# A change to a kernel

A Trainium2 kernel in raw Bass. Each change is traced through the code before it is run; then its result is given, and at the end why.

## The inputs

From the reference program:

~~~python
kernel_name = 'mk_gnn_resnorm_d4_gnn_r64_9af2a5'
~~~

The reference program's inputs, by name, type and shape:

~~~text
x: float32 [10000, 512]
src: int32 [2500]
dst: int32 [2500]
edge_attr_20: float32 [2500, 20]
edge_attr_4: float32 [2500, 4]
edge_attr_64: float32 [2500, 64]
edge_weight: float32 [2500]
L0_gnn_W1: float32 [1088, 512]
L0_gnn_b1: float32 [512]
L0_gnn_W2: float32 [512, 512]
L0_gnn_b2: float32 [512]
L0_gnn_W3: float32 [1024, 512]
L0_gnn_b3: float32 [512]
L0_gnn_W4: float32 [512, 512]
L0_gnn_b4: float32 [512]
L0_gnn_gamma: float32 [512]
L0_gnn_beta: float32 [512]
L1_gnn_W_l: float32 [512, 512]
L1_gnn_b_l: float32 [512]
L1_gnn_W_r: float32 [512, 512]
L1_gnn_gamma: float32 [512]
L1_gnn_beta: float32 [512]
L2_gnn_w_in2f_s: float32 [128, 32]
L2_gnn_w_in2f_v: float32 [128, 32]
L2_gnn_W1: float32 [20, 32]
L2_gnn_b1: float32 [32]
L2_gnn_W2: float32 [32, 192]
L2_gnn_b2: float32 [192]
L2_gnn_w_f2o1_s: float32 [64, 128]
L2_gnn_w_f2o1_v: float32 [64, 128]
L2_gnn_w_f2o2_s: float32 [128, 128]
L2_gnn_w_f2o2_v: float32 [128, 128]
L3_gnn_W: float32 [512, 1536]
~~~

## The kernel

This version passes the check below. Parts that the changes do not touch are left out, as marked.

~~~python
from contextlib import ExitStack, contextmanager
import numpy as np
import concourse.bass as bass
from concourse import mybir
F32 = mybir.dt.float32
I32 = mybir.dt.int32
ALU = mybir.AluOpType
ACT = mybir.ActivationFunctionType
AX_X = mybir.AxisListType.X
P = 128
N = 10000
D = 512
KB = D // P
E = 2500
EDGE_TILES = -(-E // P)
LAST_START = E - P
OVERLAP = (EDGE_TILES - 1) * P - LAST_START
ROWS = 10240
NODE_TILES = ROWS // P
# ... lines 20 to 23 left out
F = 32
B = 128
HEADS = 8
HD = D // HEADS
ATT = D + HEADS
LN_EPS = 1e-5
# ... lines 30 to 33 left out
def at_rows(index_column):
    return bass.IndirectOffsetOnAxis(ap=index_column, axis=0)
# ... lines 36 to 71 left out
        block = ctx.enter_context(nc.Block())
# ... lines 73 to 218 left out
        bias = sb("bias", [P, 2, KB])
        attrT = sb("attrT", [EDGE64, EDGE_TILES * P])
        x_in = sb("x_in", [P, 2, 2, D])
# ... lines 222 to 228 left out
        p_T = [ps(f"p_T{i}", [P, D]) for i in range(2)]
# ... lines 230 to 234 left out
        turned, turned_out = sem("turned"), sem("turned_out")
# ... lines 236 to 250 left out
        block = ctx.enter_context(nc.Block())
# ... lines 252 to 269 left out
            def gather(t):
                if t >= 2:
                    pool.wait_ge(turned, 2 * (t - 1))
                for s in range(2):
                    pool.indirect_dma_start(
                        x_in[:, t % 2, s, :], None, k.x[:, :],
                        at_rows(k.index[:, s, t:t + 1])).then_inc(gathered[t % 2], 16)
# ... lines 277 to 308 left out
            def turn(t):
                pe.wait_ge(gathered[t % 2], 32 * (t // 2 + 1))
                for s in range(2):
                    if 2 * t + s >= 2:
                        pe.wait_ge(turned_out, 2 * t + s - 1)
                    for c in range(KB):
                        last = pe.transpose(p_T[s][:, c * P:(c + 1) * P], x_in[:, t % 2, s, c * P:(c + 1) * P],
                                            k.ident[:, :])
                    last.then_inc(turned, 1)
# ... lines 318 to 366 left out
            def turn_out(t):
                for s in range(2):
                    g = t // GROUP
                    act.wait_ge(turned, 2 * t + s + 1)
                    if g >= 2:
                        act.wait_ge(pre, chunk[0, g - 2, GROUP - 1] + 1)
                    nc.scalar.activation(xT[:, g % 2, s, :, (t % GROUP) * P:(t % GROUP + 1) * P],
                                         p_T[s][:, :].rearrange("p (c e) -> p c e", c=KB), ACT.Copy
                                         ).then_inc(turned_out, 1)
# ... lines 376 to 434 left out
def phase(nc, prefix):
    sems = []
    with ExitStack() as ctx:
        def sem(name):
            sems.append(nc.alloc_semaphore(prefix + name))
            return sems[-1]
        yield (lambda name, shape, dt=F32: ctx.enter_context(nc.sbuf_tensor(prefix + name, shape, dt)),
               lambda name, shape: ctx.enter_context(nc.psum_tensor(prefix + name, shape, F32)), sem)
    nc.clear_and_free_semaphores(sems)
    nc.all_engine_barrier()
def row_scale(pool, k, var, mean, tmp, rstd, shift, done, base, norms=1):
    factor, add = (1.0, LN_EPS) if norms == 1 else (1.0 + LN_EPS + LN_EPS ** 2, LN_EPS ** 3)
    nc = k.nc
    pool.sem_inc(k.passed_pool, 1)
    nc.gpsimd.tensor_scalar(tmp, var, factor, add, ALU.mult, ALU.add).then_inc(done, 1)
    pool.wait_ge(done, base + 1)
    nc.gpsimd.tensor_tensor(rstd, tmp, k.minus_half[:, 0:1], ALU.pow).then_inc(done, 1)
    pool.wait_ge(done, base + 2)
    pool.sem_inc(k.passed_pool, 1)
    nc.gpsimd.tensor_scalar(shift, mean, rstd, -1.0, ALU.mult, ALU.mult).then_inc(done, 1)
def dense_phase(nc, k):
    with phase(nc, "d_") as (sb, ps, sem), ExitStack() as ctx:
        two = lambda name, shape=(P, D): [sb(f"{name}{i}", list(shape)) for i in range(2)]
        xT, x, z, h, den, rec, u, uT = (two("xT", (P, KB, P)), two("x"), two("z"), two("h"),
                                        two("den"), two("rec"), two("u"), two("uT", (P, KB, P)))
        xb, y, yn, yg, xbeta, zz, x1, x1T, p_row, p_sq = (
            two("xb"), two("y"), two("yn"), two("yg"), two("xbeta"), two("zz"), two("x1"),
            two("x1T", (P, KB, P)), two("p"), two("psq"))
        stats, mv, small = two("stats", (P, 2, 6)), two("mv", (P, 2, 2)), two("small", (P, 2, 4))
# ... lines 464 to 466 left out
        xT_in, x_in, z_in, x1_out, p_out = ([sem(f"{n}{i}") for i in range(2)]
                                            for n in ("xT_in", "x_in", "z_in", "x1_out", "p_out"))
        h_pre, h_done, exp_done, den_done, rec_done, step_done, u_done, u_turned, uT_done = (
            sem(n) for n in ("h_pre", "h_done", "exp", "den", "rec", "step", "u", "u_turned", "uT"))
        o_done, xb_done, y_done, st_done, mv_done, sc_done, yn_done, xbeta_done, yg_done, zz_done = (
            sem(n) for n in ("o", "xb", "y", "st", "mv", "sc", "yn", "xbeta", "yg", "zz"))
# ... lines 473 to 475 left out
        DEPTH, PEELED = 5, 8
        def run(eng, stages):
            def turn(i, par):
                for lag, f in stages:
                    if not isinstance(i, int) or 0 <= i - lag < NODE_TILES:
                        f(i - lag, (par - lag) % 2)
            for i in range(PEELED):
                turn(i, i % 2)
            with eng.Fori(PEELED, NODE_TILES - 2, 2) as i:
                turn(i, 0)
                turn(i + 1, 1)
            for i in range(NODE_TILES - 2, NODE_TILES + DEPTH):
                turn(i, i % 2)
        def landed(i, par):
            return 16 * (i // 2 + 1) if isinstance(i, int) else (i + (2 - par)) * 8
        def rows(table, i):
            return table[bass.ds(i * P, P), :]
        block = ctx.enter_context(nc.Block())
# ... lines 494 to 496 left out
            def load(i, b):
                if not isinstance(i, int) or i >= 2:
                    sp.wait_ge(h_pre, i - 1)
                sp.dma_start(xT[b][:, :, :], k.xT[bass.ds(i * P, P), :].rearrange("p (c n) -> p c n", c=KB)
                             ).then_inc(xT_in[b], 16)
                if not isinstance(i, int) or i >= 2:
                    sp.wait_ge(h_done, i - 1)
                sp.dma_start(z[b][:, :], rows(k.sum0, i)).then_inc(z_in[b], 16)
# ... lines 505 to 530 left out
            def first(i):
                return isinstance(i, int) and i < 2
# ... lines 533 to 562 left out
        def _(act):
# ... lines 564 to 570 left out
            def normalise_y(i, b):
# ... lines 572 to 574 left out
                nc.scalar.activation(yn[b][:, :], y[b][:, :], ACT.Identity, bias=small[b][:, 0, 2:3],
                                     scale=small[b][:, 0, 1:2]).then_inc(yn_done, 1)
# ... lines 577 to 591 left out
            def normalise_x1(i, b):
# ... lines 593 to 596 left out
                nc.scalar.activation(x1[b][:, :], zz[b][:, :], ACT.Identity, bias=small[b][:, 1, 2:3],
                                     scale=small[b][:, 1, 1:2]).then_inc(x1_done, 1)
# ... lines 599 to 608 left out
        def _(dve):
            first = lambda i: isinstance(i, int) and i < 2
# ... lines 611 to 667 left out
        def _(pool):
            first = lambda i: isinstance(i, int) and i < 2
# ... lines 670 to 703 left out
def aggregate_phase(nc, k):
    with phase(nc, "a_") as (sb, ps, sem), ExitStack() as ctx:
# ... lines 706 to 712 left out
        p_T, p_A, p_S = ([ps(f"p_{n}{i}", [P, D]) for i in range(2)] for n in "TAS")
        p_sum, p_sq = ps("p_sum", [P, D]), ps("p_sq", [P, D])
        x_in, new_in = [sem(f"x_in{i}") for i in range(4)], [sem(f"new_in{i}") for i in range(4)]
        old_in, w_in, turned, turned_out, a_done, a_out, s_done, s_out, scattered = (
# ... lines 717 to 719 left out
        block = ctx.enter_context(nc.Block())
        @block.sync
        def _(sp):
            sp.dma_start(wl[:, :, :], k.L1_Wl.rearrange("(c p) n -> p c n", p=P)).then_inc(w_in, 16)
            for out, r in ((gamma, k.L1_gamma), (beta, k.L1_beta), (bl, k.L1_bl)):
                sp.dma_start(out[:, :], r.rearrange("(a n) -> a n", a=1).to_broadcast([P, D])).then_inc(w_in, 16)
# ... lines 726 to 752 left out
        def _(pe):
            def turn(t):
                pe.wait_ge(x_in[t % 4], 16 * (t // 4 + 1))
                if t >= 2:
                    pe.wait_ge(turned_out, t - 1)
                for c in range(KB):
                    last = nc.tensor.transpose(p_T[t % 2][:, c * P:(c + 1) * P],
                                               k.src_rows_sb[:, t, c * P:(c + 1) * P], k.ident[:, :])
                last.then_inc(turned, 1)
# ... lines 762 to 769 left out
            for t in range(EDGE_TILES):
# ... lines 771 to 775 left out
                for c in range(KB):
                    last = nc.tensor.matmul(p_A[t % 2][:, :], xT[t % 2][:, c, :], wl[:, c, :],
# ... lines 778 to 784 left out
            for t in range(EDGE_TILES):
                pe.wait_ge(share_done, t + 1)
                pe.wait_ge(both_done, 2 * t + 2)
                last = t == EDGE_TILES - 1
# ... lines 789 to 792 left out
        def _(act):
            def turn_out(t):
                act.wait_ge(turned, t + 1)
                if t >= 2:
                    act.wait_ge(a_done, t - 1)
                nc.scalar.activation(xT[t % 2][:, :, :], p_T[t % 2][:, :].rearrange("p (c n) -> p c n", c=KB),
                                     ACT.Copy).then_inc(turned_out, 1)
            def sum_out(t):
# ... lines 801 to 803 left out
                nc.scalar.activation(tile_sum[t % 2][:, :], p_S[t % 2][:, :], ACT.Copy).then_inc(s_out, 1)
# ... lines 805 to 817 left out
        def _(dve):
            for t in range(EDGE_TILES):
# ... lines 820 to 826 left out
                nc.vector.tensor_tensor(both[t % 2][:, :], k.dst_rows_sb[:, t, :], old[:, t, :], ALU.add
# ... lines 828 to 832 left out
                nc.vector.tensor_tensor(both[t % 2][:, :], both[t % 2][:, :], old[:, t, :], ALU.mult
# ... lines 834 to 841 left out
            step(nc.vector.tensor_scalar(mean[:, :], p_sum[:, :], 1.0 / N, None, ALU.mult))
            step(nc.vector.tensor_tensor(tmp[:, :], mean[:, :], mean[:, :], ALU.mult))
            step(nc.vector.scalar_tensor_tensor(out=var[:, :], in0=p_sq[:, :], scalar=1.0 / N, in1=tmp[:, :],
                                                op0=ALU.mult, op1=ALU.subtract))
            step(nc.vector.tensor_scalar(var[:, :], var[:, :], 0.0, LN_EPS, ALU.max, ALU.add))
            dve.wait_ge(power_done, 2)
            step(nc.vector.tensor_tensor(k.bn_scale[:, :], tmp[:, :], gamma[:, :], ALU.mult))
            step(nc.vector.tensor_tensor(mean[:, :], mean[:, :], bl[:, :], ALU.add))
# ... lines 850 to 941 stand in the diff
        ws, wv = sb("ws", [P, F]), sb("wv", [P, F])
        other = [sb(f"other{i}", [P, D]) for i in range(4)]
        a, y, featT = ([sb(f"{n}{i}", [P, D]) for i in range(2)] for n in ("a", "y", "featT"))
        stats, mv, small = ([sb(f"{n}{i}", [P, w]) for i in range(2)] for n, w in (("stats", 6), ("mv", 2), ("small", 4)))
        edge, part, tile_sum = ([sb(f"{n}{i}", [P, w]) for i in range(2)]
                                for n, w in (("edge", 8 * F), ("part", 3 * F), ("tile_sum", 8 * F)))
        p_T, p_F, p_S = ([ps(f"p_{n}{i}", [P, D]) for i in range(2)] for n in "TFS")
        w_in = sem("w_in")
        other_in = [sem(f"other_in{i}") for i in range(4)]
        scaled, shifted, leaky, y_done, st, mv_done, sc, x2_done = (
            sem(n) for n in ("scaled", "shifted", "leaky", "y", "st", "mv", "sc", "x2"))
        turned, turned_out, feat, s_part, v_part, dot, edge_done, s_done, s_out, scattered = (
            sem(n) for n in ("turned", "turned_out", "feat", "s_part", "v_part", "dot", "edge", "s_done", "s_out", "scat"))
# ... lines 955 to 960 left out
        block = ctx.enter_context(nc.Block())
        @block.sync
        def _(sp):
            sp.dma_start(ws[:, :], k.L2_ws).then_inc(w_in, 16)
            sp.dma_start(wv[:, :], k.L2_wv).then_inc(w_in, 16)
        @block.gpsimd
        def _(pool):
            def gather(u):
                if u >= 4:
                    pool.wait_ge(y_done if u - 4 < T else scaled, u - 3)
                table, side = (k.x1, 1) if u < T else (k.p, 0)
                pool.indirect_dma_start(other[u % 4][:, :], None, table[:, :],
                                        at_rows(k.index[:, side, u % T:u % T + 1])).then_inc(other_in[u % 4], 16)
            def scale(u):
                if u >= T:
                    pool.wait_ge(other_in[u % 4], 16 * (u // 4 + 1))
                if u >= 2:
                    pool.wait_ge(y_done, u - 1)
                nc.gpsimd.tensor_tensor(a[u % 2][:, :], p_of(u), k.bn_scale[:, :], ALU.mult).then_inc(scaled, 1)
            def row(u):
                b = u % 2
                pool.wait_ge(mv_done, u + 1)
                if u >= 2:
                    pool.wait_ge(x2_done, u - 1)
                row_scale(pool, k, mv[b][:, 1:2], mv[b][:, 0:1], small[b][:, 0:1], small[b][:, 1:2],
                          small[b][:, 2:3], sc, 3 * u)
# ... lines 987 to 1005 left out
        def _(dve):
            def norm(u):
# ... lines 1008 to 1052 left out
        def _(act):
            def x2_row(u):
                b = u % 2
                act.wait_ge(sc, 3 * u + 3)
                nc.scalar.activation(x2_of(u), y[b][:, :], ACT.Identity, bias=small[b][:, 2:3],
                                     scale=small[b][:, 1:2]).then_inc(x2_done, 1)
            def turn_out(t):
                act.wait_ge(turned, t + 1)
                if t >= 2:
                    act.wait_ge(feat, t - 1)
                nc.scalar.activation(featT[t % 2][:, :], p_T[t % 2][:, :], ACT.Copy).then_inc(turned_out, 1)
            def sum_out(t):
# ... lines 1065 to 1067 left out
                nc.scalar.activation(tile_sum[t % 2][:, :], p_S[t % 2][:, 0:8 * F], ACT.Copy).then_inc(s_out, 1)
# ... lines 1069 to 1076 left out
        def _(pe):
            def turn(t):
                pe.wait_ge(x2_done, t + 1)
                if t >= 2:
                    pe.wait_ge(turned_out, t - 1)
                x2 = k.dst_rows_sb[:, t, :]
                vector = x2[:, B:].rearrange("p (b c) -> p c b", c=3)
                for c in range(4):
                    last = nc.tensor.transpose(p_T[t % 2][:, c * P:(c + 1) * P],
                                               x2[:, 0:B] if c == 0 else vector[:, c - 1, :], k.ident[:, :])
                last.then_inc(turned, 1)
            def features(t):
                pe.wait_ge(turned_out, t + 1)
                if t >= 2:
                    pe.wait_ge(edge_done, t - 1)
                for c in range(4):
                    last = nc.tensor.matmul(p_F[t % 2][:, c * F:(c + 1) * F], featT[t % 2][:, c * P:(c + 1) * P],
                                            (ws if c == 0 else wv)[:, :], start=True, stop=True)
                last.then_inc(feat, 1)
            def tile_sums(t):
# ... lines 1097 to 1101 left out
                nc.tensor.matmul(p_S[t % 2][:, 0:8 * F], k.same_src[:, t, :], edge[t % 2][:, :], start=True, stop=True
                                 ).then_inc(s_done, 1)
            pe.wait_ge(w_in, 32)
            for u in range(T + 3):
                if u < T:
                    turn(u)
                if 1 <= u <= T:
                    features(u - 1)
                if 0 <= u - 2 < T:
# ... lines 1111 to 1120 stand in the diff
        y = [sb(f"y{i}", [P, D]) for i in range(2)]
        stats, mv, small = ([sb(f"{n}{i}", [P, w]) for i in range(2)] for n, w in (("stats", 6), ("mv", 2), ("small", 4)))
# ... lines 1123 to 1129 stand in the diff
        def rows_of(u):
            return (k.src_rows_sb, k.dst_rows_sb)[u % 2][:, u // 2, :]
        block = ctx.enter_context(nc.Block())
        @block.sync
# ... lines 1134 to 1146 stand in the diff
                if u >= 2:
# ... lines 1148 to 1174 stand in the diff
                    nc.tensor.matmul(p_O[b][:, 0:P], w1s[:, :], sumT[b][:, 0, :], start=True, stop=True)
                    nc.tensor.matmul(p_O[b][:, P:D], w1v[:, :], sumT[b][:, 1:4, :].rearrange("k c n -> k (c n)"),
                                     start=True, stop=True).then_inc(first_done, 1)
            def second(n):
                for u in range(BATCH * n, BATCH * (n + 1)):
                    b = u % 2
                    pe.wait_ge(ssp_done, n + 1)
                    if u >= 2:
                        pe.wait_ge(y_done, u - 1)
                    for c in range(4):
# ... lines 1185 to 1190 stand in the diff
                if n:
# ... lines 1192 to 1206 stand in the diff
                        nc.scalar.activation(outT[n % 2][:, u % BATCH, :], p_O[b][:, :], ACT.Copy,
                                             scale=(2 * F) ** -0.5).then_inc(first_out, 1)
                    act.wait_ge(first_out, BATCH * (n + 1))
                    if n:
                        act.wait_ge(ssp_done, n)
                    for out, in_, func, bias, scale in (
# ... lines 1213 to 1215 left out
                        nc.scalar.activation(out, in_, func, bias=bias, scale=scale).then_inc(act_steps, 1)
                        steps += 1
                        act.wait_ge(act_steps, steps)
                if n:
                    for u in range(BATCH * (n - 1), BATCH * n):
                        b = u % 2
# ... lines 1222 to 1227 stand in the diff
                if n < NB:
                    dve.wait_ge(first_out, BATCH * (n + 1))
                    nc.vector.tensor_scalar(pos[:, :, :], outT[n % 2][:, :, 0:B], 0.0, None, ALU.max
# ... lines 1231 to 1233 left out
                    nc.vector.scalar_tensor_tensor(out=outT[n % 2][:, :, 0:B], in0=logs[:, :, :], scalar=-LOG2,
                                                   in1=pos[:, :, :], op0=ALU.add, op1=ALU.add).then_inc(ssp_done, 1)
                    dve.wait_ge(ssp_done, n + 1)
                if n:
                    for u in range(BATCH * (n - 1), BATCH * n):
# ... lines 1239 to 1243 left out
                        nc.vector.scalar_tensor_tensor(out=y[b][:, 0:B], in0=p_R[b][:, 0:B], scalar=inv,
                                                       in1=x2[:, 0:B], op0=ALU.mult, op1=ALU.add).then_inc(y_s, 1)
                        nc.vector.scalar_tensor_tensor(
                            out=y[b][:, B:D].rearrange("p (d c) -> p c d", c=3),
                            in0=p_R[b][:, B:D].rearrange("p (c d) -> p c d", c=3), scalar=inv,
                            in1=x2[:, B:D].rearrange("p (d c) -> p c d", c=3), op0=ALU.mult, op1=ALU.add
                            ).then_inc(y_done, 1)
                        dve.wait_ge(y_s, u + 1)
                        dve.wait_ge(y_done, u + 1)
                        nc.vector.bn_stats(stats[b][:, :], y[b][:, :]).then_inc(st, 1)
                        dve.wait_ge(st, u + 1)
# ... lines 1255 to 1263 stand in the diff
        prod = sb("prod", [P, D])
        diag = sb("diag", [HEADS, HEADS, P])
        away = [sb(f"away{i}", [P, P]) for i in range(2)]
        cand = sb("cand", [P, HEADS, P])
        tile_max, known = ([sb(f"{n}{i}", [P, HEADS]) for i in range(2)] for n in ("tile_max", "known"))
        p_T = [ps(f"p_T{i}", [P, D]) for i in range(2)]
        p_q, p_k, p_w = ps("p_q", [P, D]), ps("p_k", [P, D]), ps("p_w", [HEADS, P])
        p_all = ps("p_all", [P, HEADS, P])
        w_in, known_in, max_gone = sem("w_in"), sem("known_in"), sem("max_gone")
        turned, turned_out, q_done, k_done, q_out, prod_done, aw_done, aw_turned, diag_done, spread = (
            sem(n) for n in ("turned", "turned_out", "q_done", "k_done", "q_out", "prod", "aw", "aw_turned", "diag", "spread"))
        away_done, cand_done, tile_max_done, merged = (sem(n) for n in ("away", "cand", "tile_max", "merged"))
        block = ctx.enter_context(nc.Block())
        @block.sync
# ... lines 1278 to 1283 stand in the diff
            def turn(t):
                for s, rows in enumerate((k.src_rows_sb, k.dst_rows_sb)):
                    if t >= 1:
                        pe.wait_ge(turned_out, 2 * t - 1 + s)
                    for c in range(KB):
                        last = nc.tensor.transpose(p_T[s][:, c * P:(c + 1) * P], rows[:, t, c * P:(c + 1) * P],
                                                   k.ident[:, :])
                    last.then_inc(turned, 1)
            def scores(t):
# ... lines 1293 to 1295 left out
                nc.tensor.transpose(p_w[:, :], k.scores[:, t, :], k.ident[:, :]).then_inc(aw_turned, 1)
            def spread_scores(t):
# ... lines 1298 to 1300 left out
                for half in range(2):
                    hs = slice(half * HEADS // 2, (half + 1) * HEADS // 2)
                    last = nc.tensor.matmul(p_all[:, hs, :], k.ones[0:HEADS, :], diag[:, hs, :], start=True, stop=True)
                last.then_inc(spread, 1)
            turn(0)
            pe.wait_ge(w_in, 32)
            for t in range(T + 1):
                if t < T:
                    pe.wait_ge(turned_out, 2 * t + 2)
                    if t:
                        pe.wait_ge(q_out, t)
                    for c in range(KB):
                        last = nc.tensor.matmul(p_q[:, :], srcT[t % 2][:, c, :], wqk[:, c, 0:D],
                                                start=(c == 0), stop=(c == KB - 1))
                    last.then_inc(q_done, 1)
                if t:
                    scores(t - 1)
                if t < T:
# ... lines 1319 to 1322 left out
                    for c in range(KB):
                        last = nc.tensor.matmul(p_k[:, :], k.dst_rows_sb[:, t, c * P:(c + 1) * P], wqk[:, c, D:2 * D],
                                                start=(c == 0), stop=(c == KB - 1))
                    last.then_inc(k_done, 1)
# ... lines 1327 to 1329 left out
        def _(act):
            def turn_out(t):
                act.wait_ge(turned, 2 * t + 1)
                if t >= 2:
                    act.wait_ge(q_done, t - 1)
                nc.scalar.activation(srcT[t % 2][:, :, :], p_T[0][:, :].rearrange("p (c n) -> p c n", c=KB), ACT.Copy
                                     ).then_inc(turned_out, 1)
                act.wait_ge(turned, 2 * t + 2)
                nc.scalar.activation(k.dst_rows_sb[:, t, :], p_T[1][:, :], ACT.Copy).then_inc(turned_out, 1)
            turn_out(0)
            for t in range(T):
# ... lines 1341 to 1343 left out
                nc.scalar.activation(away[t % 2][:, :], same, ACT.Copy, bias=-BIG, scale=BIG).then_inc(away_done, 1)
                act.wait_ge(q_done, t + 1)
                if t >= 2:
                    act.wait_ge(prod_done, t - 1)
# ... lines 1348 to 1353 stand in the diff
                dve.wait_ge(known_in, 16 * (t + 1))
                nc.vector.tensor_tensor(known[t % 2][:, :], known[t % 2][:, :], tile_max[t % 2][:, :], ALU.max
                                        ).then_inc(merged, 1)
            def tile_maximum(t):
# ... lines 1358 to 1361 left out
                nc.vector.tensor_tensor(cand[:, :, :], p_all[:, :, :],
                                        away[t % 2][:, :].rearrange("p (a e) -> p a e", a=1)
                                        .to_broadcast([P, HEADS, P]), ALU.add).then_inc(cand_done, 1)
# ... lines 1365 to 1369 left out
            for t in range(T + 1):
                if t < T:
# ... lines 1372 to 1375 left out
                    nc.vector.tensor_tensor(prod[:, :], p_k[:, :], q[t % 2][:, :], ALU.mult).then_inc(prod_done, 1)
                    dve.wait_ge(prod_done, t + 1)
                    nc.vector.tensor_reduce(k.scores[:, t, :], prod[:, :].rearrange("p (h f) -> p h f", h=HEADS), AX_X,
                                            ALU.add).then_inc(aw_done, 1)
# ... lines 1380 to 1382 left out
                if t < T:
                    dve.wait_ge(aw_turned, t + 1)
                    if t:
                        dve.wait_ge(spread, t)
                    nc.vector.tensor_tensor(
# ... lines 1388 to 1393 stand in the diff
                if t:
# ... lines 1395 to 1400 stand in the diff
            pool.wait_ge(max_gone, 16 * T)
def values_phase(nc, k):
    with phase(nc, "v_") as (sb, ps, sem), ExitStack() as ctx:
        T = EDGE_TILES
        top = sb("top", [P, T, HEADS])
# ... lines 1406 to 1416 stand in the diff
                if t >= 4:
                    pool.wait_ge(top_in[t % 4], 16 * (t // 4))
# ... lines 1419 to 1429 stand in the diff
            def tile_sums(t):
                pe.wait_ge(both_done, t + 1)
                pe.wait_ge(weights_in, t + 1)
# ... lines 1433 to 1437 left out
            for t in range(T):
                if t >= 2:
                    pe.wait_ge(both_done, t - 1)
                for c in range(KB):
                    last = nc.tensor.matmul(p_v[t % 2][:, :], k.dst_rows_sb[:, t, c * P:(c + 1) * P], k.wv[:, c, :],
                                            start=(c == 0), stop=(c == KB - 1))
                last.then_inc(v_done, 1)
# ... lines 1445 to 1448 left out
        def _(dve):
# ... lines 1450 to 1452 left out
            for t in range(T):
# ... lines 1454 to 1457 left out
                nc.vector.tensor_copy(both[t % 2][:, D:ATT], weight[:, t, :]).then_inc(weights_in, 1)
                nc.vector.tensor_tensor(
                    both[t % 2][:, 0:D].rearrange("p (h f) -> p h f", h=HEADS),
# ... lines 1461 to 1466 stand in the diff
                act.wait_ge(less, t + 1)
                nc.scalar.activation(weight[:, t, :], top[:, t, :], ACT.Exp).then_inc(weighed, 1)
            for t in range(T):
                act.wait_ge(s_done, t + 1)
                if t >= 2:
# ... lines 1472 to 1477 stand in the diff
        sums = [sb(f"sums{i}", [P, ATT]) for i in range(4)]
        inv = [sb(f"inv{i}", [P, HEADS]) for i in range(2)]
        y, out = ([sb(f"{n}{i}", [P, D]) for i in range(2)] for n in ("y", "out"))
        stats, mv, small = ([sb(f"{n}{i}", [P, w]) for i in range(2)] for n, w in (("stats", 6), ("mv", 2), ("small", 4)))
        sums_in = [sem(f"sums_in{i}") for i in range(4)]
        inv_done, att, y_done, st, mv_done, sc, out_done, gone = (
            sem(n) for n in ("inv", "att", "y", "st", "mv", "sc", "out", "gone"))
        block = ctx.enter_context(nc.Block())
        @block.gpsimd
        def _(pool):
            def gather(t):
                if t >= 4:
                    pool.wait_ge(att, t - 3)
                pool.indirect_dma_start(sums[t % 4][:, :], None, k.sum3[:, :], at_rows(k.index[:, 0, t:t + 1])
                                        ).then_inc(sums_in[t % 4], 16)
            for t in range(3):
                gather(t)
            for t in range(T + 2):
                if t + 3 < T:
                    gather(t + 3)
                if t < T:
                    b = t % 2
                    pool.wait_ge(mv_done, t + 1)
                    if t >= 2:
                        pool.wait_ge(out_done, t - 1)
                    row_scale(pool, k, mv[b][:, 1:2], mv[b][:, 0:1], small[b][:, 0:1], small[b][:, 1:2],
                              small[b][:, 2:3], sc, 3 * t)
                if 0 <= t - 1 < T:
                    pool.wait_ge(out_done, t)
                    if t >= 2:
                        pool.wait_ge(gone, 16 * (t - 1))
                    pool.indirect_dma_start(k.out[:, :], at_rows(k.unique[:, 0, t - 1:t]), out[(t - 1) % 2][:, :], None
                                            ).then_inc(gone, 16)
            pool.wait_ge(gone, 16 * T)
        @block.vector
        def _(dve):
            for t in range(T):
                b = t % 2
                dve.wait_ge(sums_in[t % 4], 16 * (t // 4 + 1))
                if t >= 2:
                    dve.wait_ge(att, t - 1)
                nc.vector.reciprocal(inv[b][:, :], sums[t % 4][:, D:ATT]).then_inc(inv_done, 1)
                dve.wait_ge(inv_done, t + 1)
                if t >= 2:
                    dve.wait_ge(out_done, t - 1)
# ... lines 1523 to 1536 left out
        def _(act):
            for t in range(T):
                b = t % 2
                act.wait_ge(sc, 3 * t + 3)
                if t >= 2:
                    act.wait_ge(gone, 16 * (t - 1))
                nc.scalar.activation(out[b][:, :], y[b][:, :], ACT.Identity, bias=small[b][:, 2:3],
                                     scale=small[b][:, 1:2]).then_inc(out_done, 1)
# ... lines 1545 to 1550 left out
def build(nc, args, out, debug=None):
# ... lines 1552 to 1590 left out
    k.sum0, k.x1, k.p, k.sum2, k.sum3, k.max3 = (
        kinds.get(name) if name in kinds else nc.dram_tensor(name, [ROWS, width], F32).ap() for name, width in TABLES)
    with ExitStack() as ctx:
        ctx.enter_context(nc.allow_non_contiguous_dma(reason="bias columns and strided weights"))
        sb = lambda name, shape, dt=F32: ctx.enter_context(nc.sbuf_tensor(name, shape, dt))
        sem = lambda name: ctx.enter_context(nc.semaphore(name))
        k.ident, k.ones, k.minus_half = sb("ident", [P, P]), sb("ones", [P, P]), sb("minus_half", [P, 4])
        k.index, k.unique = sb("index", [P, 2, EDGE_TILES], I32), sb("unique", [P, 2, EDGE_TILES], I32)
# ... lines 1599 to 1601 left out
        k.filters = sb("filters", [P, EDGE_TILES, 8, F])
        k.filters_done, k.dense_weights_in, k.acc_zero, k.half_set, k.passed_dve, k.passed_pool = sem("filters_done"), sem("dense_weights_in"), sem("acc_zero"), sem("half_set"), sem("passed_dve"), sem("passed_pool")
        setup_phase(nc, k)
        k.column_acc = sb("column_acc", [P, 2, D])
        with ExitStack() as dense:
            sbd = lambda name, shape: dense.enter_context(nc.sbuf_tensor(name, shape, F32))
# ... lines 1608 to 1610 left out
            dense_phase(nc, k)
        k.bn_scale, k.bn_shift = sb("bn_scale", [P, D]), sb("bn_shift", [P, D])
# ... lines 1613 to 1620 stand in the diff
        values_phase(nc, k)
        attended_rows_phase(nc, k)
def kernel(**inputs):
# ... lines 1624 to 1630 left out
    arrays = {
        "x": x,
        "xT": np.ascontiguousarray(x.reshape(NODE_TILES, P, KB, P).transpose(0, 3, 2, 1)).reshape(ROWS, D),
# ... lines 1634 to 1651 left out
~~~

## The check

Each version is built for the chip and then run in the instruction-level simulator with its race detector on. The run must end, and the outputs must be finite and agree with the reference within bounds. A version can fail by a data race, a semaphore race, a deadlock, NaN or inf, wrong values, a read of memory that it has not written, or a refusal by the build. The simulator fills memory that was never written with NaN and refuses most reads of bytes that still belong to an earlier tile.

## Change 1, to the kernel above

~~~diff
--- before.py
+++ after.py
@@ -850,92 +850,55 @@
             step(nc.vector.tensor_tensor(mean[:, :], bl[:, :], mean[:, :], ALU.subtract))
             step(nc.vector.tensor_tensor(mean[:, :], mean[:, :], k.bn_scale[:, :], ALU.mult))
             step(nc.vector.tensor_tensor(k.bn_shift[:, :], mean[:, :], beta[:, :], ALU.add))
-def final_rows_phase(nc, k):
-    with phase(nc, "f_") as (sb, ps, sem), ExitStack() as ctx:
-        two = lambda name, shape=(P, D): [sb(f"{name}{i}", list(shape)) for i in range(2)]
-        p, x1, a, y, out = two("p"), two("x1"), two("a"), two("y"), two("out")
-        stats, mv, small = two("stats", (P, 6)), two("mv", (P, 2)), two("small", (P, 4))
-        p_in, x_in, out_gone = ([sem(f"{n}{i}") for i in range(2)] for n in ("p_in", "x_in", "out_gone"))
-        scaled, shifted, leaky, y_done, st, mv_done, sc, out_done = (
-            sem(n) for n in ("scaled", "shifted", "leaky", "y", "st", "mv", "sc", "out"))
-        DEPTH = 2
-        def run(eng, stages):
-            def turn(i, par):
-                for lag, f in stages:
-                    if not isinstance(i, int) or 0 <= i - lag < NODE_TILES:
-                        f(i - lag, (par - lag) % 2)
-            for i in range(DEPTH + 2):
-                turn(i, i % 2)
-            with eng.Fori(DEPTH + 2, NODE_TILES - 1, 2) as i:
-                turn(i, 0)
-                turn(i + 1, 1)
-            for i in range(NODE_TILES, NODE_TILES + DEPTH):
-                turn(i, i % 2)
-        def landed(i, par):
-            return 16 * (i // 2 + 1) if isinstance(i, int) else (i + (2 - par)) * 8
-        first = lambda i: isinstance(i, int) and i < 2
-        rows = lambda table, i: table[bass.ds(i * P, P), :]
-        block = ctx.enter_context(nc.Block())
-        @block.sync
-        def _(sp):
-            def load(i, b):
-                if not first(i):
-                    sp.wait_ge(scaled, i - 1)
-                sp.dma_start(p[b][:, :], rows(k.p, i)).then_inc(p_in[b], 16)
-                if not first(i):
-                    sp.wait_ge(y_done, i - 1)
-                sp.dma_start(x1[b][:, :], rows(k.x1, i)).then_inc(x_in[b], 16)
-            def store(i, b):
-                sp.wait_ge(out_done, i + 1)
-                sp.dma_start(rows(k.out, i), out[b][:, :]).then_inc(out_gone[b], 16)
-            run(sp, [(0, load), (2, store)])
-            for b in range(2):
-                sp.wait_ge(out_gone[b], 16 * (NODE_TILES // 2))
-        @block.gpsimd
-        def _(pool):
-            def scale(i, b):
-                pool.wait_ge(p_in[b], landed(i, b))
-                if not first(i):
-                    pool.wait_ge(leaky, i - 1)
-                nc.gpsimd.tensor_tensor(a[b][:, :], p[b][:, :], k.bn_scale[:, :], ALU.mult).then_inc(scaled, 1)
-                pool.wait_ge(scaled, i + 1)
-                nc.gpsimd.tensor_tensor(a[b][:, :], a[b][:, :], k.bn_shift[:, :], ALU.add).then_inc(shifted, 1)
-            def row(i, b):
-                pool.wait_ge(mv_done, i + 1)
-                if not first(i):
-                    pool.wait_ge(out_done, i - 1)
-                row_scale(pool, k, mv[b][:, 1:2], mv[b][:, 0:1], small[b][:, 0:1], small[b][:, 1:2],
-                          small[b][:, 2:3], sc, 3 * i, norms=3)
-            run(pool, [(0, scale), (1, row)])
-        @block.vector
-        def _(dve):
-            def norm(i, b):
-                dve.wait_ge(shifted, i + 1)
-                nc.vector.scalar_tensor_tensor(out=a[b][:, :], in0=a[b][:, :], scalar=0.01, in1=a[b][:, :],
-                                               op0=ALU.mult, op1=ALU.max).then_inc(leaky, 1)
-                dve.wait_ge(leaky, i + 1)
-                dve.wait_ge(x_in[b], landed(i, b))
-                if not first(i):
-                    dve.wait_ge(out_done, i - 1)
-                nc.vector.scalar_tensor_tensor(out=y[b][:, :], in0=x1[b][:, :], scalar=2.0, in1=a[b][:, :],
-                                               op0=ALU.mult, op1=ALU.add).then_inc(y_done, 1)
-                dve.wait_ge(y_done, i + 1)
-                nc.vector.bn_stats(stats[b][:, :], y[b][:, :]).then_inc(st, 1)
-                dve.wait_ge(st, i + 1)
-                if not first(i):
-                    dve.wait_ge(sc, 3 * i - 3)
-                dve.sem_inc(k.passed_dve, 1)
-                nc.vector.bn_aggr(mv[b][:, :], stats[b][:, :]).then_inc(mv_done, 1)
-            run(dve, [(0, norm)])
-        @block.scalar
-        def _(act):
-            def out_row(i, b):
-                act.wait_ge(sc, 3 * i + 3)
-                if not first(i):
-                    act.wait_ge(out_gone[b], landed(i - 2, b))
-                nc.scalar.activation(out[b][:, :], y[b][:, :], ACT.Identity, bias=small[b][:, 2:3],
-                                     scale=small[b][:, 1:2]).then_inc(out_done, 1)
-            run(act, [(1, out_row)])
+def plain_load(nc, k, sp, i):
+    b = i % 2
+    if i >= 2:
+        sp.wait_ge(k.plain_y, i - 1)
+    sp.dma_start(k.plain_p_rows[b][:, :], k.p[i * P:(i + 1) * P, :]).then_inc(k.plain_p_in[b], 16)
+    sp.dma_start(k.plain_x1_rows[b][:, :], k.x1[i * P:(i + 1) * P, :]).then_inc(k.plain_x1_in[b], 16)
+def plain_store(nc, k, sp, i):
+    b = i % 2
+    sp.wait_ge(k.plain_out, i + 1)
+    sp.dma_start(k.out[i * P:(i + 1) * P, :], k.plain_y_rows[b][:, :]).then_inc(k.plain_gone[b], 16)
+def plain_scale(nc, k, pool, i):
+    b = i % 2
+    pool.wait_ge(k.plain_p_in[b], 16 * (i // 2 + 1))
+    nc.gpsimd.tensor_tensor(k.plain_p_rows[b][:, :], k.plain_p_rows[b][:, :], k.bn_scale[:, :], ALU.mult
+                            ).then_inc(k.plain_scaled, 1)
+def plain_norm(nc, k, dve, i):
+    b = i % 2
+    a, y = k.plain_p_rows[b], k.plain_y_rows[b]
+    dve.wait_ge(k.plain_scaled, i + 1)
+    nc.vector.tensor_tensor(a[:, :], a[:, :], k.bn_shift[:, :], ALU.add).then_inc(k.plain_shifted, 1)
+    dve.wait_ge(k.plain_shifted, i + 1)
+    nc.vector.scalar_tensor_tensor(out=a[:, :], in0=a[:, :], scalar=0.01, in1=a[:, :], op0=ALU.mult, op1=ALU.max
+                                   ).then_inc(k.plain_leaky, 1)
+    dve.wait_ge(k.plain_leaky, i + 1)
+    dve.wait_ge(k.plain_x1_in[b], 16 * (i // 2 + 1))
+    if i >= 2:
+        dve.wait_ge(k.plain_gone[b], 16 * (i // 2))
+    nc.vector.scalar_tensor_tensor(out=y[:, :], in0=k.plain_x1_rows[b][:, :], scalar=2.0, in1=a[:, :],
+                                   op0=ALU.mult, op1=ALU.add).then_inc(k.plain_y, 1)
+    dve.wait_ge(k.plain_y, i + 1)
+    nc.vector.bn_stats(k.plain_stats[b][:, :], y[:, :]).then_inc(k.plain_st, 1)
+    dve.wait_ge(k.plain_st, i + 1)
+    if i >= 2:
+        dve.wait_ge(k.plain_sc, 3 * i - 3)
+    nc.vector.bn_aggr(k.plain_mv[b][:, :], k.plain_stats[b][:, :]).then_inc(k.plain_mv_done, 1)
+def plain_row_scale(nc, k, pool, i):
+    b = i % 2
+    mv, small = k.plain_mv[b], k.plain_small[b]
+    pool.wait_ge(k.plain_mv_done, i + 1)
+    if i >= 2:
+        pool.wait_ge(k.plain_out, i - 1)
+    row_scale(pool, k, mv[:, 1:2], mv[:, 0:1], small[:, 0:1], small[:, 1:2], small[:, 2:3], k.plain_sc, 3 * i,
+              norms=3)
+def plain_row(nc, k, act, i):
+    b = i % 2
+    y, small = k.plain_y_rows[b], k.plain_small[b]
+    act.wait_ge(k.plain_sc, 3 * i + 3)
+    nc.scalar.activation(y[:, :], y[:, :], ACT.Identity, bias=small[:, 2:3], scale=small[:, 1:2]
+                         ).then_inc(k.plain_out, 1)
 def edge_rows_phase(nc, k):
     with phase(nc, "e_") as (sb, ps, sem), ExitStack() as ctx:
         T = EDGE_TILES
@@ -1111,10 +1074,10 @@
                     tile_sums(u - 2)
 def equivariant_phase(nc, k):
     with phase(nc, "q_") as (sb, ps, sem), ExitStack() as ctx:
-        U, BATCH = 2 * EDGE_TILES, 4
+        U, BATCH, AHEAD = 2 * EDGE_TILES, 4, 8
         NB = U // BATCH
         w1s, w1v, w2s, w2v = sb("w1s", [2 * F, B]), sb("w1v", [2 * F, B]), sb("w2s", [B, B]), sb("w2v", [B, B])
-        sums = [sb(f"sums{i}", [P, 8 * F]) for i in range(4)]
+        sums = [sb(f"sums{i}", [P, 8 * F]) for i in range(AHEAD)]
         sumT = [sb(f"sumT{i}", [2 * F, 4, P]) for i in range(2)]
         outT = [sb(f"outT{i}", [P, BATCH, D]) for i in range(2)]
         mag, low, logs, pos = (sb(n, [P, BATCH, B]) for n in ("mag", "low", "logs", "pos"))
@@ -1123,7 +1086,7 @@
         p_T = [ps(f"p_T{i}", [2 * F, 4, P]) for i in range(2)]
         p_O, p_R = ([ps(f"p_{n}{i}", [P, D]) for i in range(2)] for n in "OR")
         w_in = sem("w_in")
-        sums_in = [sem(f"sums_in{i}") for i in range(4)]
+        sums_in = [sem(f"sums_in{i}") for i in range(AHEAD)]
         turned, turned_out, first_done, first_out, act_steps, pos_done, ssp_done, second_done = (
             sem(n) for n in ("turned", "turned_out", "first", "first_out", "act", "pos", "ssp", "second"))
         y_s, y_done, st, mv_done, sc, x3_done = (sem(n) for n in ("y_s", "y", "st", "mv", "sc", "x3"))
@@ -1134,13 +1097,17 @@
         def _(sp):
             for out, w in ((w1s, k.L2_o1s), (w1v, k.L2_o1v), (w2s, k.L2_o2s), (w2v, k.L2_o2v)):
                 sp.dma_start(out[:, :], w).then_inc(w_in, 16)
+            for u in range(U):
+                plain_load(nc, k, sp, u)
+                if u >= 2:
+                    plain_store(nc, k, sp, u - 2)
         @block.gpsimd
         def _(pool):
             def gather(u):
-                if u >= 4:
-                    pool.wait_ge(turned, u - 3)
-                pool.indirect_dma_start(sums[u % 4][:, :], None, k.sum2[:, :],
-                                        at_rows(k.index[:, u % 2, u // 2:u // 2 + 1])).then_inc(sums_in[u % 4], 16)
+                if u >= AHEAD:
+                    pool.wait_ge(turned, u - AHEAD + 1)
+                pool.indirect_dma_start(sums[u % AHEAD][:, :], None, k.sum2[:, :],
+                                        at_rows(k.index[:, u % 2, u // 2:u // 2 + 1])).then_inc(sums_in[u % AHEAD], 16)
             def row(u):
                 b = u % 2
                 pool.wait_ge(mv_done, u + 1)
@@ -1148,27 +1115,34 @@
                     pool.wait_ge(x3_done, u - 1)
                 row_scale(pool, k, mv[b][:, 1:2], mv[b][:, 0:1], small[b][:, 0:1], small[b][:, 1:2],
                           small[b][:, 2:3], sc, 3 * u)
+            for u in range(AHEAD):
+                gather(u)
             for n in range(NB + 1):
                 for u in range(BATCH * n, BATCH * (n + 1)):
-                    if n == 0:
-                        gather(u)
+                    if u < U:
+                        plain_scale(nc, k, pool, u)
                     if n >= 1:
                         row(u - BATCH)
-                    if n >= 0 and u + BATCH < U:
-                        gather(u + BATCH)
+                    if u + AHEAD < U:
+                        gather(u + AHEAD)
+                    if 1 <= u <= U:
+                        plain_row_scale(nc, k, pool, u - 1)
         @block.tensor
         def _(pe):
             pe.wait_ge(w_in, 64)
+            def turn(u):
+                pe.wait_ge(sums_in[u % AHEAD], 16 * (u // AHEAD + 1))
+                if u >= 2:
+                    pe.wait_ge(turned_out, u - 1)
+                for c in range(4):
+                    last = nc.tensor.transpose(p_T[u % 2][:, c, :], sums[u % AHEAD][:, c * 2 * F:(c + 1) * 2 * F],
+                                               k.ident[:, :])
+                last.then_inc(turned, 1)
             def first(n):
                 for u in range(BATCH * n, BATCH * (n + 1)):
                     b = u % 2
-                    pe.wait_ge(sums_in[u % 4], 16 * (u // 4 + 1))
-                    if u >= 2:
-                        pe.wait_ge(turned_out, u - 1)
-                    for c in range(4):
-                        last = nc.tensor.transpose(p_T[b][:, c, :], sums[u % 4][:, c * 2 * F:(c + 1) * 2 * F],
-                                                   k.ident[:, :])
-                    last.then_inc(turned, 1)
+                    if u + 1 < U:
+                        turn(u + 1)
                     pe.wait_ge(turned_out, u + 1)
                     if u >= 2:
                         pe.wait_ge(first_out, u - 1)
@@ -1185,6 +1159,7 @@
                         last = nc.tensor.matmul(p_R[b][:, c * P:(c + 1) * P], outT[n % 2][:, u % BATCH, c * P:(c + 1) * P],
                                                 (w2s if c == 0 else w2v)[:, :], start=True, stop=True)
                     last.then_inc(second_done, 1)
+            turn(0)
             for n in range(NB + 1):
                 if n < NB:
                     first(n)
@@ -1192,15 +1167,19 @@
                     second(n - 1)
         @block.scalar
         def _(act):
+            def turn_out(u):
+                act.wait_ge(turned, u + 1)
+                if u >= 2:
+                    act.wait_ge(first_done, u - 1)
+                nc.scalar.activation(sumT[u % 2][:, :, :], p_T[u % 2][:, :, :], ACT.Copy).then_inc(turned_out, 1)
             steps = 0
+            turn_out(0)
             for n in range(NB + 1):
                 if n < NB:
                     for u in range(BATCH * n, BATCH * (n + 1)):
                         b = u % 2
-                        act.wait_ge(turned, u + 1)
-                        if u >= 2:
-                            act.wait_ge(first_done, u - 1)
-                        nc.scalar.activation(sumT[b][:, :, :], p_T[b][:, :, :], ACT.Copy).then_inc(turned_out, 1)
+                        if u + 1 < U:
+                            turn_out(u + 1)
                         act.wait_ge(first_done, u + 1)
                         if n >= 2:
                             act.wait_ge(second_done, BATCH * (n - 1))
@@ -1222,6 +1201,11 @@
                         act.wait_ge(sc, 3 * u + 3)
                         nc.scalar.activation(rows_of(u), y[b][:, :], ACT.Identity, bias=small[b][:, 2:3],
                                              scale=small[b][:, 1:2]).then_inc(x3_done, 1)
+                        if u + BATCH <= U:
+                            plain_row(nc, k, act, u + BATCH - 1)
+                else:
+                    for u in range(1, BATCH):
+                        plain_row(nc, k, act, u - 1)
         @block.vector
         def _(dve):
             for n in range(NB + 1):
@@ -1255,9 +1239,15 @@
                         if u >= 2:
                             dve.wait_ge(sc, 3 * u - 3)
                         nc.vector.bn_aggr(mv[b][:, :], stats[b][:, :]).then_inc(mv_done, 1)
+                        if u + BATCH < U:
+                            plain_norm(nc, k, dve, u + BATCH)
+                else:
+                    for u in range(BATCH):
+                        plain_norm(nc, k, dve, u)
 def scores_phase(nc, k):
     with phase(nc, "s_") as (sb, ps, sem), ExitStack() as ctx:
         T = EDGE_TILES
+        PLAIN = 2 * T
         wqk = sb("wqk", [P, KB, 2 * D])
         srcT = [sb(f"srcT{i}", [P, KB, P]) for i in range(2)]
         q = [sb(f"q{i}", [P, D]) for i in range(2)]
@@ -1278,6 +1268,9 @@
         def _(sp):
             sp.dma_start(wqk[:, :, :], k.L3_W[:, 0:2 * D].rearrange("(c p) n -> p c n", p=P)).then_inc(w_in, 16)
             sp.dma_start(k.wv[:, :, :], k.L3_W[:, 2 * D:3 * D].rearrange("(c p) n -> p c n", p=P)).then_inc(w_in, 16)
+            for i in range(PLAIN, PLAIN + T):
+                plain_load(nc, k, sp, i)
+                plain_store(nc, k, sp, i - 2)
             sp.wait_ge(w_in, 32)
         @block.tensor
         def _(pe):
@@ -1348,6 +1341,7 @@
                 nc.scalar.activation(q[t % 2][:, :], p_q[:, :], ACT.Copy, scale=float(HD) ** -0.5).then_inc(q_out, 1)
                 if t + 1 < T:
                     turn_out(t + 1)
+                plain_row(nc, k, act, PLAIN + t - 1)
         @block.vector
         def _(dve):
             def merge(t):
@@ -1388,6 +1382,7 @@
                         diag[:, :, :], p_w[:, :].rearrange("h (a e) -> h a e", a=1).to_broadcast([HEADS, HEADS, P]),
                         k.ident[0:HEADS, 0:HEADS].rearrange("h (g a) -> h g a", a=1).to_broadcast([HEADS, HEADS, P]),
                         ALU.mult).then_inc(diag_done, 1)
+                    plain_norm(nc, k, dve, PLAIN + t)
         @block.gpsimd
         def _(pool):
             for t in range(T):
@@ -1395,6 +1390,9 @@
                     pool.wait_ge(max_gone, 16 * t)
                 pool.indirect_dma_start(known[t % 2][:, :], None, k.max3[:, :], at_rows(k.index[:, 0, t:t + 1])
                                         ).then_inc(known_in, 16)
+                plain_scale(nc, k, pool, PLAIN + t)
+                if t:
+                    plain_row_scale(nc, k, pool, PLAIN + t - 1)
                 pool.wait_ge(merged, t + 1)
                 pool.indirect_dma_start(k.max3[:, :], at_rows(k.unique[:, 0, t:t + 1]), known[t % 2][:, :], None
                                         ).then_inc(max_gone, 16)
@@ -1406,11 +1404,21 @@
         weight = sb("weight", [P, T, HEADS])
         both = [sb(f"both{i}", [P, ATT]) for i in range(2)]
         tile_sum = [sb(f"tile_sum{i}", [P, ATT]) for i in range(2)]
+        PLAIN = 3 * T
         p_v, p_S, p_W = ([ps(f"p_{n}{i}", [P, D]) for i in range(2)] for n in "vSW")
         top_in = [sem(f"top_in{i}") for i in range(4)]
         v_done, less, weighed, weights_in, both_done, s_done, s_out, scattered = (
             sem(n) for n in ("done", "less", "weighed", "weights_in", "both", "s_done", "s_out", "scattered"))
         block = ctx.enter_context(nc.Block())
+        @block.sync
+        def _(sp):
+            for i in range(PLAIN, PLAIN + T):
+                plain_load(nc, k, sp, i)
+                plain_store(nc, k, sp, i - 2)
+            for i in range(PLAIN + T - 2, PLAIN + T):
+                plain_store(nc, k, sp, i)
+            for b in range(2):
+                sp.wait_ge(k.plain_gone[b], 16 * (NODE_TILES // 2))
         @block.gpsimd
         def _(pool):
             for t in range(T):
@@ -1419,11 +1427,14 @@
                 pool.indirect_dma_start(top[:, t, :], None, k.max3[:, :], at_rows(k.index[:, 0, t:t + 1])
                                         ).then_inc(top_in[t % 4], 16)
             for t in range(T):
+                plain_scale(nc, k, pool, PLAIN + t)
+                plain_row_scale(nc, k, pool, PLAIN + t - 1)
                 pool.wait_ge(s_out, 2 * t + 2)
                 if t:
                     pool.wait_ge(scattered, 16 * t)
                 pool.indirect_dma_start(k.sum3[:, :], at_rows(k.unique[:, 0, t:t + 1]), tile_sum[t % 2][:, :], None,
                                         compute_op=ALU.add).then_inc(scattered, 16)
+            plain_row_scale(nc, k, pool, PLAIN + T - 1)
             pool.wait_ge(scattered, 16 * T)
         @block.tensor
         def _(pe):
@@ -1461,6 +1472,7 @@
                     p_v[t % 2][:, :].rearrange("p (h f) -> p h f", h=HEADS),
                     weight[:, t, :].rearrange("p (h a) -> p h a", a=1).to_broadcast([P, HEADS, HD]), ALU.mult
                     ).then_inc(both_done, 1)
+                plain_norm(nc, k, dve, PLAIN + t)
         @block.scalar
         def _(act):
             for t in range(T):
@@ -1472,6 +1484,8 @@
                     act.wait_ge(scattered, 16 * (t - 1))
                 nc.scalar.activation(tile_sum[t % 2][:, 0:D], p_S[t % 2][:, :], ACT.Copy).then_inc(s_out, 1)
                 nc.scalar.activation(tile_sum[t % 2][:, D:ATT], p_W[t % 2][:, 0:HEADS], ACT.Copy).then_inc(s_out, 1)
+                plain_row(nc, k, act, PLAIN + t - 1)
+            plain_row(nc, k, act, PLAIN + T - 1)
 def attended_rows_phase(nc, k):
     with phase(nc, "o_") as (sb, ps, sem), ExitStack() as ctx:
         T = EDGE_TILES
@@ -1613,8 +1627,15 @@
         k.src_rows_sb, k.dst_rows_sb = sb("src_rows_sb", [P, EDGE_TILES, D]), sb("dst_rows_sb", [P, EDGE_TILES, D])
         k.scores = sb("scores", [P, EDGE_TILES, HEADS])
         aggregate_phase(nc, k)
-        final_rows_phase(nc, k)
         edge_rows_phase(nc, k)
+        k.plain_p_rows, k.plain_x1_rows, k.plain_y_rows = (
+            [sb(f"plain_{n}{i}", [P, D]) for i in range(2)] for n in ("p", "x1", "y"))
+        k.plain_stats, k.plain_mv, k.plain_small = (
+            [sb(f"plain_{n}{i}", [P, w]) for i in range(2)] for n, w in (("stats", 6), ("mv", 2), ("small", 4)))
+        k.plain_p_in, k.plain_x1_in, k.plain_gone = (
+            [sem(f"plain_{n}{i}") for i in range(2)] for n in ("p_in", "x1_in", "gone"))
+        k.plain_scaled, k.plain_shifted, k.plain_leaky, k.plain_y, k.plain_st, k.plain_mv_done, k.plain_sc, k.plain_out = (
+            sem("plain_" + n) for n in ("scaled", "shifted", "leaky", "y_done", "st", "mv_done", "sc", "out"))
         equivariant_phase(nc, k)
         k.wv = sb("wv", [P, KB, D])
         scores_phase(nc, k)
~~~

### Trace

1. Hunks in order.
   - `final_rows_phase` is removed, with its own buffers and semaphores. Six helpers replace it: `plain_load`, `plain_store`, `plain_scale`, `plain_norm`, `plain_row_scale` and `plain_row`. They work on the `k.plain_*` buffers and semaphores.
   - `equivariant_phase`: `sums` and `sums_in` go from 4 to 8. `turn` and `turn_out` run one tile ahead. SP, Pool, ACT and DVE get plain work for tiles 0..39.
   - `scores_phase`: `PLAIN = 2 * T`, with plain work on SP, ACT, DVE and Pool.
   - `values_phase`: `PLAIN = 3 * T`, a new SP block, and plain work on Pool, DVE and ACT.
   - `build`: the plain buffers (12 KiB of rows per partition plus small ones) and 14 semaphores are allocated after `edge_rows_phase`.

2. Constants. `EDGE_TILES` = ceil(2500/128) = 20, so T = 20, U = 40 and NB = 10. `NODE_TILES` = 10240/128 = 80 = 40 + 20 + 20. The tile ranges 0..39, 40..59 and 60..79 cover all rows.

3. Do the removed waits leave something open? `k.out` was fully stored before the edge phases. Now the values phase ends with `sp.wait_ge(k.plain_gone[b], 16 * (NODE_TILES // 2))` = 640 for each b, ahead of the scatter into `k.out` in the last phase. The removed `dve.sem_inc(k.passed_dve, 1)` has no printed waiter, and the equivariant `bn_aggr` has none before it either. The lines that use `passed_dve` are left out.

4. Buffer reuse inside the helpers, taking each tile to run once.
   - Load of tile i waits `plain_y >= i-1`, so the y step of tile i-2 has finished reading p and x1.
   - The write of `y[b]` waits `plain_gone[b] >= 16*(i//2)`, the stores of every earlier tile of that parity.
   - `bn_aggr` waits `plain_sc >= 3i-3`, which is the end of `row_scale` for i-2.
   - `small` waits `plain_out >= i-1`.
   
   All of these depend on `plain_out` equalling the number of distinct tiles normalised. Each parity also has its own DMA semaphores, with one load in flight on each.

5. The one-ahead turn in equivariant. `turn(u)` waits `turned_out >= u-1`, so `p_T[u%2]` has been drained of u-2. `turn_out(u)` waits `first_done >= u-1`, so `sumT[u%2]` is free. `gather(u)` waits `turned >= u-7`, so slot u%8 has been read. At u = 0, PE does turn(0), turn(1), then first(0) after turned_out 1. ACT does turn_out(0), turn_out(1), then waits first_done 1. No circle appears. At batch 1, `turn(8)` needs gather(8), which Pool issues at u = 0 once turned is 1. At the last tile, `u + 1 < U` stops both sides at 39.

6. Could the plain work block in equivariant? For n = 0, DVE runs plain_norm 0..3 and ACT runs plain_row 0..2. Pool does scale(0), gather(8), scale(1), gather(9), row_scale(0), and so on. plain_norm(2) needs `plain_gone[0] >= 16`, that is store(0), after plain_row(0). SP issues store(0) after load(2), which needs plain_y 1. That moves. For n = 1, Pool u = 4 does scale(4), row(0), gather(12), row_scale(3). row(0) needs DVE's first aggr of n = 1, which needs turns up to 8, already gathered. plain_norm(5) needs store(3), after plain_row(3), which ACT runs at u = 0 of n = 1. It progresses. For n = 9, plain_norm(39) needs store(37), after plain_row(37) at ACT u = 34, fed by Pool's row_scale(37) at u = 38. No hang.

7. Which tile ends equivariant on each engine?
   - SP: loads to 39, stores to 37.
   - Pool: `if 1 <= u <= U` reaches u = 40, so row_scale(39) is done and plain_sc = 120.
   - DVE: `u + BATCH < U` ends at plain_norm(39), so plain_y = 40.
   - ACT: `if u + BATCH <= U: plain_row(..., u + BATCH - 1)`. In n = 10, u runs 36..39, and u = 36 gives 40 <= 40, so plain_row(39) is issued. Counting: n = 0 does 0, 1, 2; n = 1..9 do 3..38, four each; n = 10 does 39. That makes 40 calls, and plain_out = 40.

8. Does the scores phase start where that ended?
   - SP: load(40), store(38), load(41), store(39), and so on. This matches.
   - Pool: scale(40+t), and `if t: plain_row_scale(..., PLAIN + t - 1)`, so 40 comes first, at t = 1. This matches, since 39 is done.
   - DVE: plain_norm(40+t). This matches.
   - ACT: `plain_row(nc, k, act, PLAIN + t - 1)` stands in `for t in range(T)` with no `if t`. At t = 0 it is plain_row(39), a second time.

9. What does the second plain_row(39) do? Its wait, `plain_sc >= 3*39+3 = 120`, is already met. It reads and rewrites `plain_y_rows[1]` in place with the same scale and shift, and raises plain_out to 41. Meanwhile SP's store(39) waits only `plain_out >= 40`, which was true before the phase began, and load(41) ahead of it waits `plain_y >= 40`, also true. So the DMA reading `y[1]` and ACT writing `y[1]` have nothing between them. The barrier between the phases precedes both. Neither is ordered by queue, since they are on different engines.

10. Is there an order by another chain? ACT at t = 0 waits on `q_done` and `turn_out` items, none of which follow store(39). SP waits on none of ACT's later increments. plain_norm(41) waits `plain_gone[1] >= 320`, which follows store(39) but not the duplicate ACT write. Nothing closes the pair.

11. Consequences further on. store(40) waits `plain_out >= 41`, now met by the duplicate, while the real plain_row(40) comes at t = 1. So the store of `y[0]` is free to overlap both DVE's write for tile 40 and ACT's normalisation. From then on every store runs one ahead of its data, and the `plain_out >= i-1` guard on `small` is one short. The total reaches 81 instead of 80, so waits are met early and nothing hangs.

12. Values phase. Pool does row_scale(59) at t = 0 and 79 at the end. ACT does 59..78 and then 79. Pool's row_scale(59) waits plain_mv_done 60, from plain_norm(59) in scores. The counts fit apart from the extra one in plain_out. The Pool, DVE and ACT plain calls there are consistent in order.

13. Space. `src_rows_sb` and `dst_rows_sb` take 80 KiB, `filters` 20, plain rows 12, and the scores phase about 35 with `wv` 8. Even with the remaining globals this stays well under about 208 KiB per partition, so no refusal is indicated. The new tensor ops are SBUF on Pool, DVE and ACT, which the engines allow.

14. Weighing. Tile 39 normalised twice would also give wrong values in its rows if the second write came before the store, but the unordered ACT write against the DMA read of `plain_y_rows[1]` holds on every schedule, and tile 40 adds another such pair. With the race detector on, that should be reported before any comparison of values. A hang is unlikely because the extra increment only loosens waits. The forecast is a data race in the scores phase on the plain y rows.

Verdict before the run: it fails with a data race (chance of passing: 4 in 100).

### Result

The version failed with a data race.

~~~text
RaceCondition: Single-core race (core 0)
WRITE(plain_y1) without proper synchronization with prior op READ(plain_y1) that updates plain_gone1 to 320, but this WRITE only waited on plain_gone1 >= 304 since its last clear or decrement (1085 increments before that are not counted). The prior op is SDMA packets on HWDGE queue of SP (qSPDynamicHW) engines 0,1,2,3,4,5,6,7,8,9,10,11,12,13,14,15 (#567 on engine 0).
Prior Instruction I-10779 :  SP DMACopy wait:S[plain_out]>=40 out=[dt.float32@out_rows_set+2555904:[[512, 128], [1, 512]]] in=[dt.float32@plain_y1_set:[[512, 128], [1, 512]]] queue=qSPDynamicHW mode=Copy oob_is_err=True cce_op=AluOpType.bypass single_packet=False ant_dge_precooked=True  update:S[plain_gone1]+=16
Current Instruction I-11442 : ACT Activation wait:S[plain_sc]>=120 out=[dt.float32@plain_y1_set:[[512, 128], [1, 512]]] in=[dt.float32@plain_y1_set:[[512, 128], [1, 512]], dt.float32@plain_small1_set+2:[[4, 128], [1, 1]], dt.float32@plain_small1_set+1:[[4, 128], [1, 1]], 0] func=ActivationFunctionType.Identity  update:S[plain_out]++1
~~~

## Trying a fix

Steps 8 and 9 found it. I-10779 is store(39), admitted by plain_out>=40 and raising plain_gone1 to 320; I-11442, waiting plain_sc>=120, is the duplicate plain_row(39) in scores_phase at t = 0. ACT needs Pool's missing guard; the values phase properly starts at 59.

~~~diff
--- before.py
+++ after.py
@@ -1342,5 +1342,6 @@
                 if t + 1 < T:
                     turn_out(t + 1)
-                plain_row(nc, k, act, PLAIN + t - 1)
+                if t:
+                    plain_row(nc, k, act, PLAIN + t - 1)
         @block.vector
         def _(dve):
~~~

ACT now normalises 0..39, then 40..58, then 59..79, each once, so plain_out ends at 80 and store(i) follows its own row. Row 40+t-1 still has its Pool row_scale at the same t, before Pool waits on merged, so the stricter waits should not form a circle. The remaining risk is a second fault hidden behind the first, in left-out DVE lines or in the values phase. Chance of passing: 88 in 100.

The patched version passed the check.

The run confirms that guarding ACT's call removes the race and that no second fault shows in the check. The patch cures the fault with one guard, adds no waits, and gives up only the duplicate call, so the interleaving stays. Each phase's ACT sequence now joins the next, and no other printed boundary repeats a tile. The patched version was not run on a chip.

## Why change 1 failed

The deciding rule, from the race message, is that a write must be ordered after the prior read of the same bytes, here by its own wait or by a chain of others, after the count that the store raises. A counting wait such as store's `plain_out >= i + 1` names a tile only while each tile raises the count once.

Before the change both held. `run` in `final_rows_phase` carried each engine through all tiles in one phase, under `0 <= i - lag < NODE_TILES`, so no boundary could repeat one. `out_row` wrote a separate `out` buffer after waiting on `out_gone`.

A chip would be exposed too: the Trainium skill's page "Trainium Architecture — The Big Picture" calls unsynchronised concurrent access to the same memory a real hazard, and in the failing code store(40), waiting `plain_out >= 41`, may go before `plain_row(40)`.

The trace in hindsight. Steps 7 and 8 decided it: the count of 40 calls, then the missing `if t`. Step 9 names exactly the pair in the message.

Step 11 is false where it lets store(40) "overlap both DVE's write for tile 40": SP issues `plain_load` of 42 first, which waits `plain_y >= 41`, met only after DVE's y write for tile 40. Only ACT's normalisation is exposed.

Step 10 is false in "SP waits on none of ACT's later increments": store(40) waits `plain_out >= 41`; the words hold only up to store(39).

Step 4 is too wide in "All of these depend on `plain_out`": the load waits `plain_y` and `bn_aggr` waits `plain_sc`, which the duplicate does not raise; only the y write, through the store, and `small` rest on `plain_out`.

Step 11's total of 81 recounts as 40 + 20 + 21; the patched version makes it 40 + 19 + 21 = 80. Step 13's margin rests on globals partly left out; the results show that both versions built and ran. The second pair, store(40) against `plain_row(40)`, goes with the same repair.

To carry over. When a software-pipelined helper is split over several phases, count for each engine which tile it ends and starts on at every phase boundary. A lagged call such as `PLAIN + t - 1` needs a first-trip guard where the previous phase already did that tile.
